# A change to a kernel

A Trainium2 kernel in raw Bass. Each change is traced through the code before it is run; then its result is given, and at the end why.

## The inputs

From the reference program:

~~~python
kernel_name = 'mk_vit_tower_postln_d1_tok_img256_r4_e53fb5'
~~~

The reference program's inputs, by name, type and shape:

~~~text
x: float32 [4, 64, 56, 56]
L0_tok_W1: float32 [576, 64]
L0_tok_b1: float32 [64]
L0_tok_W2: float32 [64, 576]
L0_tok_b2: float32 [576]
L0_tok_W3: float32 [576, 64]
L0_tok_b3: float32 [64]
L0_attn_edge_index: int32 [2, 16384]
L0_attn_edge_attr: float32 [16384, 3]
L0_attn_Wq: float32 [64, 64]
L0_attn_bq: float32 [64]
L0_attn_Wk: float32 [64, 64]
L0_attn_bk: float32 [64]
L0_attn_Wv: float32 [64, 64]
L0_attn_bv: float32 [64]
L0_attn_Wo: float32 [64, 64]
L0_attn_bo: float32 [64]
L0_attn_We: float32 [3, 8]
L0_attn_be: float32 [8]
L0_ffn_gate_w: float32 [64, 16]
L0_ffn_gate_b: float32 [16]
L0_ffn_w1: float32 [16, 64, 128]
L0_ffn_b1: float32 [16, 128]
L0_ffn_w2: float32 [16, 128, 64]
L0_ffn_b2: float32 [16, 64]
L0_ffn_gamma: float32 [64]
L0_ffn_beta: float32 [64]
~~~

## The kernel

This version passes the check below. Parts that the changes do not touch are left out, as marked.

~~~python
from contextlib import ExitStack
import numpy as np
import concourse.bass as bass
from concourse import mybir
ALU = mybir.AluOpType
ACT = mybir.ActivationFunctionType
AX = mybir.AxisListType
F32 = mybir.dt.float32
BF16 = mybir.dt.bfloat16
I32 = mybir.dt.int32
U32 = mybir.dt.uint32
B, C, HW, K = 4, 64, 56, 3
N = HW * HW
PADW = HW + 2
H, HD = 8, 8
E_EDGES = 16384
EXP, FF = 16, 128
P = 128
CH = 8 * HW
NCH = N // CH
TM = CH // 4
NT = N // TM
KT = -(-N // P)
NP = KT * P
TAIL = N - (KT - 1) * P
TPC = N - TAIL
TAPS_LO = [0, 1, 2, 6, 8]
TAPS_HI = [3, 4, 5, 7]
NSLOT = len(TAPS_LO)
# ... lines 30 to 35 left out
class Steps:
    def __init__(self, eng, sem):
        self.eng, self.sem, self.base, self.n = eng, sem, 0, 0
    def loop(self, base):
        self.base, self.n = base, 0
    def __call__(self, ins):
        self.n += 1
        ins.then_inc(self.sem, 1)
        self.eng.wait_ge(self.sem, self.base + self.n)
class Core:
    def __init__(self, nc, io, out, ctx):
        self.nc, self.io, self.out, self.ctx = nc, io, out, ctx
        def keep(name, shape, dt):
            return ctx.enter_context(nc.sbuf_tensor(name, shape, dt))
        def scratch(name, shape, dt):
            return nc.dram_tensor(name, shape, dt, kind="Internal").ap()
        self.w1 = keep("tok_w1", [P, NSLOT, C], F32)
        self.w2 = keep("tok_w2", [C, NSLOT, P], F32)
# ... lines 54 to 64 stand in the diff
        self.x_tm = keep("x_token_major", [TM, B * NT, C], F32)
        self.values = keep("values", [P, B * H, KT, HD + 1], F32)
        self.flag = keep("need_maximum", [1, 1], I32)
        self.d_qk = scratch("qk_parts", [3, 2, B * C, N], BF16)
        self.d_bias = scratch("bias_parts", [B * H, 3, NP], BF16)
        self.d_shift = scratch("shift_parts", [B * H, 3, NP], BF16)
        self.d_recip = scratch("denominator_recips", [B * H, N], F32)
        self.d_mix = scratch("mixed", [B * H, GROUPS, HD + 1, N], F32)
def setup_phase(k):
    nc, io = k.nc, k.io
    with ExitStack() as ctx:
        def sb(name, shape, dt):
            return ctx.enter_context(nc.sbuf_tensor(name, shape, dt))
        def sem(name):
            return ctx.enter_context(nc.semaphore(name))
# ... lines 80 to 82 left out
        W = KT * 2
# ... lines 84 to 104 left out
        bias = sb("key_bias", [P, KT, H], F32)
# ... lines 106 to 109 left out
        rows = sb("bias_rows", [3 * H, NP], BF16)
        zero = sb("zero_rows", [3, NP], BF16)
        ps = [ctx.enter_context(nc.psum_tensor(f"edge_ps{i}", [P, 512], F32)) for i in range(2)]
# ... lines 113 to 129 left out
        with nc.Block() as block:
            @block.sync
            def _(sp):
# ... lines 133 to 135 left out
                sp.dma_start(weight[:], io["c_weight"]).then_inc(edges_in, 16)
                sp.dma_start(we[:], io["L0_attn_We"].rearrange("a h -> (a h)").partition_broadcast(P)).then_inc(edges_in, 16)
                sp.dma_start(be[:], io["L0_attn_be"].partition_broadcast(P)).then_inc(edges_in, 16)
                def load(dst, src):
                    n_load[0] += 16
                    sp.dma_start(dst, src).then_inc(loaded, 16)
                for w, name in ((k.w1, "L0_tok_W1"), (k.w3, "L0_tok_W3")):
                    by_tap = io[name].rearrange("(c t) m -> t c m", t=K * K)
                    for s, t in enumerate(TAPS_LO):
                        load(w[0:C, s, :], by_tap[t])
                    for s, t in enumerate(TAPS_HI):
                        load(w[C:P, s, :], by_tap[t])
                load(w2raw[:], io["L0_tok_W2"])
# ... lines 149 to 162 stand in the diff
                sp.wait_ge(zeroed, 1)
                for bh in range(B * H):
                    sp.dma_start(k.d_shift[bh], zero[:]).then_inc(written, 16)
                sp.wait_ge(rowed, 1)
                for b in range(B):
                    sp.dma_start(k.d_bias[b * H:b * H + H].rearrange("h a n -> (h a) n"), rows[:]).then_inc(written, 16)
                sp.wait_ge(written, 16 * (B * H + B))
            @block.gpsimd
            def _(pool):
                nc.gpsimd.memset(zero[:], 0.0).then_inc(zeroed, 1)
                pool.wait_ge(indexed, 1)
                for t in range(KT):
                    nc.gpsimd.indirect_dma_start(
                        attr[:, t, :], None, io["L0_attn_edge_attr"],
                        bass.IndirectOffsetOnAxis(ap=edge[:, t:t + 1], axis=0)).then_inc(gathered, 16)
                pool.wait_ge(bmax_own, 1)
                nc.gpsimd.partition_all_reduce(gmax[:], bmax[:], P, bass.bass_isa.ReduceOp.max).then_inc(bmax_all, 1)
            @block.tensor
            def _(pe):
                pe.wait_ge(onehot, 1)
                for c in range(EC):
# ... lines 184 to 187 left out
                    mm = nc.tensor.matmul(ps[g % 2][:, o:o + W], onelo[:, c, :],
                                          rhs[:, c, :, :].rearrange("p h r -> p (h r)"), start=True, stop=True)
                    if c % PER == PER - 1 or c == EC - 1:
                        mm.then_inc(counted, 1)
# ... lines 192 to 197 left out
            def _(dve):
# ... lines 199 to 209 left out
                v.tensor_tensor(onelo[:], index[:].unsqueeze(1).to_broadcast([P, EC, P]),
                                tlof[:].unsqueeze(2).to_broadcast([P, EC, P]), ALU.is_equal).then_inc(onehot, 1)
# ... lines 212 to 218 left out
                step(v.tensor_tensor(keyf, keyi[:], index[:].unsqueeze(2).to_broadcast([P, EC, W]), ALU.add))
                step(v.tensor_reduce(best[:], keyf.rearrange("p c (h r) -> p h c r", r=2), AX.XY, ALU.max))
                step(v.tensor_scalar(has[:], best[:], float(KEY_BASE), None, ALU.is_ge))
                v.tensor_scalar(edge[:], best[:], float(-KEY_BASE), 0.0, ALU.add, ALU.max).then_inc(indexed, 1)
                dve.wait_ge(loaded, n_load[0])
                for s, t in enumerate(TAPS_LO):
                    step(v.tensor_copy(k.w2[:, s, 0:C], w2raw[:, t::K * K]))
                    step(v.tensor_scalar(k.b2[0:C, s:s + 1], b2raw[0:C, t:t + 1], 0.5, None, ALU.mult))
                for s, t in enumerate(TAPS_HI):
                    step(v.tensor_copy(k.w2[:, s, C:P], w2raw[:, t::K * K]))
                    step(v.tensor_scalar(k.b2[C:P, s:s + 1], b2raw[C:P, t:t + 1], 0.5, None, ALU.mult))
                step(v.memset(k.w1[C:P, NSLOT - 1, :], 0.0))
                step(v.memset(k.w2[:, NSLOT - 1, C:P], 0.0))
# ... lines 232 to 238 stand in the diff
                for a in range(3):
                    w = we[:, a * H:a * H + H].unsqueeze(1).to_broadcast([P, KT, H])
                    x = attr[:, :, a:a + 1].to_broadcast([P, KT, H])
                    step(v.tensor_tensor((term if a else bias)[:], x, w, ALU.mult))
                    if a:
                        step(v.tensor_tensor(bias[:], bias[:], term[:], ALU.add))
                step(v.tensor_tensor(bias[:], bias[:], be[:].unsqueeze(1).to_broadcast([P, KT, H]), ALU.add))
                step(v.tensor_tensor(bias[:], bias[:], has[:].unsqueeze(2).to_broadcast([P, KT, H]), ALU.mult))
                step(v.tensor_copy(masked[:], bias[:]))
                step(v.memset(masked[TAIL:P, KT - 1, :], -3.0e38))
                v.tensor_reduce(bmax[:], masked[:].rearrange("p t h -> p h t"), AX.X, ALU.max).then_inc(bmax_own, 1)
                dve.wait_ge(bmax_all, 1)
# ... lines 251 to 255 left out
                v.tensor_copy(parts[:, :, :, 2], bias[:]).then_inc(split, 1)
                dve.wait_ge(turned, 1)
                for g in range(4):
                    n = min(1024, NP - 1024 * g)
                    step(v.tensor_copy(rows[:, 1024 * g:1024 * g + n], pt[g][0:3 * H, 0:n]))
                v.memset(k.values[:], 0.0).then_inc(rowed, 1)
def tok_phase(k):
    nc, io = k.nc, k.io
    with ExitStack() as ctx:
        def sb(name, shape, dt):
            return ctx.enter_context(nc.sbuf_tensor(name, shape, dt))
        def bank(name):
            return ctx.enter_context(nc.psum_tensor(name, [P, 512], F32))
# ... lines 269 to 281 stand in the diff
        amax_b = sb("qk_abs_max_image", [P, B], F32)
        kmax = sb("k_abs_max", [C, B], F32)
        bound = sb("score_bound", [C, B], F32)
        head_sum = sb("head_sum", [C, C], F32)
        bmx = sb("bound_max", [C, 1], F32)
        bmx_all = sb("bound_max_all", [C, 1], F32)
        p_h1 = bank("p_h1")
        p_s = [bank("p_s0"), bank("p_s1")]
        p_h = bank("p_h")
        p_qk = bank("p_qk")
# ... lines 292 to 300 stand in the diff
        th_rdy = sem("tanh_ready")
        ts_rdy = sem("gated_ready")
        h_sum = sem("h_summed")
        h_rdy = sem("h_ready")
        hc_rdy = sem("h_chunk_ready")
        qk_sum = sem("qk_summed")
        hi_rdy = sem("hi_ready")
        r1_rdy = sem("rest_ready")
        mid_rdy = sem("mid_ready")
        lo_rdy = sem("lo_ready")
        stored = sem("qk_stored")
        tm_sum = sem("token_major_summed")
# ... lines 313 to 319 stand in the diff
        ball = sem("bound_shared")
        bown = sem("abs_max_ready")
        bmul = sem("bound_products_ready")
# ... lines 323 to 364 stand in the diff
            def _(pe):
                pe.sem_inc(h_sum, 1)
                pe.sem_inc(s_sum, 1)
                pe.sem_inc(qk_sum, 1)
# ... lines 369 to 422 stand in the diff
            @block.scalar
            def _(act):
                act.sem_inc(h1_rdy, 1)
# ... lines 426 to 458 stand in the diff
                dve.sem_inc(r1_rdy, 1)
                dve.sem_inc(tm_rdy, 1)
# ... lines 461 to 481 stand in the diff
                                dve.wait_ge(h_sum, it + 1)
# ... lines 483 to 509 stand in the diff
                dve.wait_ge(bown, 1)
                dve.wait_ge(kmv, 16)
                v.tensor_tensor(bound[:], amax_b[0:C, :], kmax[:], ALU.mult).then_inc(bmul, 1)
                dve.wait_ge(bsum, 1)
                v.tensor_reduce(bmx[:], p_h1[0:C, 0:B], AX.X, ALU.max).then_inc(bone, 1)
                dve.wait_ge(ball, 1)
                v.tensor_scalar(k.flag[:], bmx_all[0:1, :], SCORE_LIMIT, None, ALU.is_gt).then_inc(flagged, 1)
                dve.wait_ge(flagged, 1)
class Stage:
    LOADS = 8
    def __init__(self, k, ctx, name, n):
        nc = k.nc
# ... lines 522 to 524 left out
        self.const_in = ctx.enter_context(nc.semaphore(f"{name}_constants"))
# ... lines 526 to 529 left out
    def constants(self, sp):
        sp.wait_ge(self.cleared, 2 * len(self.q))
        for q, kk in zip(self.q, self.kk):
            sp.dma_start(q[BIAS_ROW:SHIFT_ROW, :], self.k.io["c_ones"]).then_inc(self.const_in, 16)
            sp.dma_start(kk[SHIFT_ROW:SHIFT_ROW + 3, :], self.k.io["c_ones"]).then_inc(self.const_in, 16)
    def load(self, sp, i, bh, sem):
        k = self.k
        r = 3 * HD
        for a in range(3):
            src = k.d_qk[a, 0, bass.ds(bh * HD, HD), :].unsqueeze(0).to_broadcast([3, HD, N])
            sp.dma_start(self.q[i][a * r:a * r + r, 0:N], src).then_inc(sem, 16)
            src = k.d_qk[:, 1, bass.ds(bh * HD, HD), :]
            sp.dma_start(self.kk[i][a * r:a * r + r, 0:N], src).then_inc(sem, 16)
        sp.dma_start(self.kk[i][BIAS_ROW:SHIFT_ROW, 0:N],
                     k.d_bias[bass.ds(bh, 1), :, 0:N].rearrange("o a n -> (o a) n")).then_inc(sem, 16)
        sp.dma_start(self.q[i][SHIFT_ROW:SHIFT_ROW + 3, :],
                     k.d_shift[bass.ds(bh, 1)].rearrange("o a n -> (o a) n")).then_inc(sem, 16)
def maximum_phase(k):
    nc = k.nc
    with ExitStack() as ctx:
        def sem(name):
            return ctx.enter_context(nc.semaphore(name))
        def sb(name, shape, dt):
            return ctx.enter_context(nc.sbuf_tensor(name, shape, dt))
# ... lines 554 to 556 left out
        rows = sb("shift_rows", [3 * KT, P], BF16)
        scores = ctx.enter_context(nc.psum_tensor("max_scores", [P, NCH, 512], F32))
# ... lines 559 to 565 left out
        stored = sem("max_stored")
        one = sem("max_step")
        with nc.Block() as block:
# ... lines 569 to 572 left out
            def _(sp):
                sp.sem_inc(stored, 1)
                stage.constants(sp)
                sp.wait_ge(stage.const_in, 32)
                need = sp.value_load(k.flag[0:1, 0:1], min_val=0, max_val=1)
                with sp.If(need > 0):
                    with sp.Fori(0, B * H) as bh:
# ... lines 580 to 582 left out
                        sp.dma_start(k.d_shift[bass.ds(bh, 1)].rearrange("o a (t p) -> (o a t) p", p=P),
                                     rows[:]).then_inc(stored, 16)
                    sp.wait_ge(stored, 16 * B * H + 1)
            @block.tensor
            def _(pe):
                pe.wait_ge(stage.const_in, 32)
                need = pe.value_load(k.flag[0:1, 0:1], min_val=0, max_val=1)
                with pe.If(need > 0):
                    with pe.Fori(0, B * H) as bh:
                        with pe.Fori(0, KT) as t:
                            pe.wait_ge(staged, bh * (16 * Stage.LOADS) + 16 * Stage.LOADS)
                            pe.wait_ge(reduced, bh * KT + t + 1)
                            for c in range(NCH):
                                mm = nc.tensor.matmul(scores[:, c, 0:CH], stage.q[0][:, bass.ds(t * P, P)],
                                                      stage.kk[0][:, c * CH:c * CH + CH], start=True, stop=True)
                            mm.then_inc(scored, 1)
                        pe.wait_ge(split, bh + 2)
                        pe.wait_ge(stage.const_in, 32)
# ... lines 601 to 603 left out
            def _(dve):
# ... lines 605 to 608 left out
                dve.wait_ge(stage.const_in, 32)
                need = dve.value_load(k.flag[0:1, 0:1], min_val=0, max_val=1)
                with dve.If(need > 0):
                    with dve.Fori(0, B * H) as bh:
# ... lines 613 to 624 left out
                        dve.wait_ge(stored, bh * 16 + 1)
                        dve.wait_ge(flipped, bh + 1)
                        v.tensor_copy(rows[:], turned[0:3 * KT, 0:P]).then_inc(rowed, 1)
def attention_phase(k):
    nc = k.nc
    UNIT = 2
    UNITS = (KT - 1) // UNIT
    AHEAD = 3
    RING = 6
# ... lines 634 to 642 left out
    with ExitStack() as ctx:
        def sem(name):
            return ctx.enter_context(nc.semaphore(name))
        def sb(name, shape, dt):
            return ctx.enter_context(nc.sbuf_tensor(name, shape, dt))
        def psum(name, shape):
            return ctx.enter_context(nc.psum_tensor(name, shape, F32))
# ... lines 650 to 666 left out
        stored = [sem(f"mixed_stored{i}") for i in range(2)]
        tail_clean = sem("tail_slot_zeroed")
        sums_clean = sem("sums_bank_zeroed")
        with nc.Block() as block:
            @block.gpsimd
            def _(pool):
                stage.clear()
                nc.gpsimd.memset(ptail[:], 0.0).then_inc(tail_clean, 1)
                for i in range(2):
                    nc.gpsimd.tensor_copy(vst[i][:], k.values[:, i]).then_inc(v_staged[i], 1)
# ... lines 677 to 682 left out
            def _(sp):
                sp.sem_inc(stored[0], 1)
                sp.sem_inc(stored[1], 1)
                def store(i, pair):
                    sp.wait_ge(mx_out, (pair * 2 + i) * NCH + NCH + 1)
                    for g in range(GROUPS):
                        sp.dma_start(k.d_mix[bass.ds(pair * 2 + i, 1), g].rearrange("o r n -> (o r) n"),
                                     mixed[i][32 * g:32 * g + HD + 1, :]).then_inc(stored[i], 16)
# ... lines 691 to 703 left out
            def _(pe):
                mm = nc.tensor.matmul
# ... lines 706 to 716 left out
                def mix(i, it, g):
                    if g == 0:
                        pe.wait_ge(mx_out, it + 1)
                    pe.wait_ge(e_rdy, it * UNITS + unit_of(g) + 1 + AHEAD)
                    for j in range(GROUPS):
                        t = g * GROUPS + j
                        m = mm(p_mx[32 * j:32 * j + HD + 1, 0:CH], vst[i][:, t, :], probs[:, t % (RING * UNIT), :],
                               start=(g == 0), stop=(g == BATCHES - 1))
                    m.then_inc(used, 1)
# ... lines 726 to 728 left out
                def chunk(i, c, bh, ahead):
                    it = bh * NCH + c
                    tail_scores(i, c, it)
                    for u in range(UNITS):
                        if u + AHEAD < UNITS:
                            scores(i, c, it, u + AHEAD)
                        else:
                            ahead(u + AHEAD - UNITS)
                        batches = [g for g in range(BATCHES) if unit_of(g) == u]
                        for g in batches:
                            mix(i, it, g)
                        if u == TAIL_AT:
                            tail_mix(i, it)
# ... lines 742 to 766 left out
            def _(act):
# ... lines 768 to 771 left out
                with act.Fori(0, B * H * NCH) as it:
                    for u in range(UNITS):
                        act.wait_ge(s_rdy, it * UNITS + u + 1)
                        act.wait_ge(used, it * BATCHES + freed_by(u) + SPARE)
                        at = (u % RING) * UNIT
# ... lines 777 to 793 left out
def project_phase(k):
    nc = k.nc
    SEG = N * H // P
    with ExitStack() as ctx:
        def sem(name):
            return ctx.enter_context(nc.semaphore(name))
        def sb(name, shape, dt):
            return ctx.enter_context(nc.sbuf_tensor(name, shape, dt))
# ... lines 802 to 814 left out
        hi_rdy = sem("high_sums_ready")
# ... lines 816 to 820 left out
        with nc.Block() as block:
            @block.sync
            def _(sp):
# ... lines 824 to 832 left out
                with sp.Fori(0, 2) as b:
                    for c in range(NCH):
# ... lines 835 to 838 left out
                        for half in range(2):
                            at = slice(half * C, half * C + C)
# ... lines 841 to 882 left out
            def _(pe):
                pe.sem_inc(y_sum, 1)
                with pe.Fori(0, 2) as b:
                    for c in range(NCH):
# ... lines 887 to 890 left out
                        for half in range(2):
                            at = slice(half * C, half * C + C)
# ... lines 893 to 909 left out
        self.step = Steps(nc.vector, ctx.enter_context(nc.semaphore(f"{name}_step")))
        self.eps_set = ctx.enter_context(nc.semaphore(f"{name}_eps_set"))
    def vector(self, dve, x, before=None, after=None):
        v, st, step = self.k.nc.vector, self.stat, self.step
# ... lines 914 to 951 left out
def moe_phase(k):
    nc, io = k.nc, k.io
    x_tm = k.x_tm
    NTA = B * NT
    with ExitStack() as ctx:
        def sem(name):
            return ctx.enter_context(nc.semaphore(name))
        def sb(name, shape, dt):
            return ctx.enter_context(nc.sbuf_tensor(name, shape, dt))
# ... lines 961 to 983 left out
        with ExitStack() as c1:
# ... lines 985 to 998 left out
            with nc.Block() as block:
                @block.sync
                def _(sp):
                    sp.dma_start(b1raw[:], io["L0_ffn_b1"]).then_inc(b1_in, 16)
                    def load(dst, src):
                        sp.dma_start(dst, src).then_inc(loaded, 16)
                    for half in range(2):
                        at = slice(half * C, half * C + C)
# ... lines 1007 to 1038 left out
        with ExitStack() as c2:
            def sb2(name, shape, dt):
                return c2.enter_context(nc.sbuf_tensor(name, shape, dt))
            def sem2(name):
                return c2.enter_context(nc.semaphore(name))
            xd = [sb2(f"x_doubled{i}", [TM, 4, 2, C], F32) for i in range(2)]
            rest = sb2("x_rest", [P, CH], F32)
# ... lines 1046 to 1052 left out
            gate = sb2("gate_full", [TM, NTA, EXP], F32)
# ... lines 1054 to 1057 left out
            hi_rdy = sem2("x_hi_ready")
            rest_rdy = sem2("x_rest_ready")
            mid_rdy = sem2("x_mid_ready")
            lo_rdy = sem2("x_lo_ready")
# ... lines 1062 to 1067 left out
            with nc.Block() as block:
# ... lines 1069 to 1077 left out
                def _(pe):
# ... lines 1079 to 1086 left out
                    with pe.Fori(0, NTA // 8) as it2:
                        for i in range(2):
# ... lines 1089 to 1093 left out
                            for j in range(4):
                                at = bass.ds(it * CH + j * TM, TM)
# ... lines 1096 to 1100 left out
                def _(act):
                    a = nc.scalar.activation
                    with act.Fori(0, NTA // 8) as it2:
                        for i in range(2):
                            it = it2 * 2 + i
                            act.wait_ge(flipped, it + 2)
                            at = bass.ds(it * CH, CH)
# ... lines 1108 to 1112 left out
                def _(dve):
# ... lines 1114 to 1118 left out
                    with dve.Fori(0, NTA // 8) as it2:
                        for i in range(2):
                            it = it2 * 2 + i
                            at = bass.ds(it * CH, CH)
# ... lines 1123 to 1157 left out
        with ExitStack() as c3:
            def sb3(name, shape, dt):
                return c3.enter_context(nc.sbuf_tensor(name, shape, dt))
# ... lines 1161 to 1181 left out
            h_sum = sem3("hid_summed")
            h_rdy = sem3("hid_ready")
# ... lines 1184 to 1202 left out
            with nc.Block() as block:
# ... lines 1204 to 1235 left out
                def _(pe):
# ... lines 1237 to 1239 left out
                    mm = nc.tensor.matmul
# ... lines 1241 to 1248 left out
                    def first(it, i, e):
                        at = bass.ds(it * CH, CH)
# ... lines 1251 to 1274 left out
                    def chunk(it, i, has_prev, has_next):
                        for e in range(0, EXP, 2):
                            if e + 2 < EXP:
                                first(it, i, e + 2)
                                first(it, i, e + 3)
                            elif has_next:
                                first(it + 1, 1 - i, 0)
                                first(it + 1, 1 - i, 1)
                            if e == 0:
                                biases(it, i)
                            second(it, e)
                            if e == 2 and has_prev:
                                fold_halves(it - 1)
                            if e == 8 and has_next:
                                flip_gates(it + 1)
# ... lines 1290 to 1299 left out
                def _(act):
# ... lines 1301 to 1324 left out
                    def chunk(it, i, prev, prev2, has_next):
                        for e in range(EXP):
                            relu(it, e)
                            if e == 1 and prev:
                                take_sums(it - 1)
                            if e == 4 and prev2:
                                square(1, it - 2)
                            if e == 7 and prev2:
                                root(1, it - 2)
                            if e == 11 and prev:
                                square(0, it - 1)
                            if e == 13 and prev:
                                root(0, it - 1)
                            if e == 11 and has_next:
                                take_gates(it + 1, 1 - i)
# ... lines 1340 to 1354 left out
                def _(dve):
# ... lines 1356 to 1393 left out
                    def chunk(it, prev, prev2):
                        for e in range(EXP):
                            gate_hidden(it, e)
                            if prev2:
                                if e == 0:
                                    total(1, it - 2)
                                if e == 1:
                                    mean(1, it - 2)
                                if e == 2:
                                    subtract_mean(1, it - 2)
                                if e == 5:
                                    total_squares(1, it - 2)
                                if e == 8:
                                    reciprocal(1, it - 2)
                                if e == 9:
                                    multiply(1, it - 2)
                            if prev:
                                if e == 6:
                                    add_residual(it - 1)
                                if e == 7:
                                    total(0, it - 1)
                                if e == 8:
                                    mean(0, it - 1)
                                if e == 10:
                                    subtract_mean(0, it - 1)
                                if e == 12:
                                    total_squares(0, it - 1)
                                if e == 14:
                                    reciprocal(0, it - 1)
                                if e == 15:
                                    multiply(0, it - 1)
# ... lines 1425 to 1468 left out
    arrays, io = {}, {}
# ... lines 1470 to 1472 left out
        io[name] = nc.dram_tensor(f"in_{name}", a.shape, mybir.dt.from_np(a.dtype), kind="ExternalInput").ap()
# ... lines 1474 to 1477 left out
~~~

## The check

Each version is built for the chip and then run in the instruction-level simulator with its race detector on. The run must end, and the outputs must be finite and agree with the reference within bounds. A version can fail by a data race, a semaphore race, a deadlock, NaN or inf, wrong values, a read of memory that it has not written, or a refusal by the build. The simulator fills memory that was never written with NaN and refuses most reads of bytes that still belong to an earlier tile. The race detector takes semaphore waits and drains, with what follows from them, as order. Queue order serves between TensorE's matmuls and transposes, except in the row-tile case below; on another engine it does not order a compute instruction's write after an earlier compute instruction's read, whatever the distance. It also counts as data races, when nothing orders them, two engines on one PSUM bank and 32-partition quadrant, reads included; two matmuls from different row tiles of one tiling mode into one bank and quadrant; and two Pool instructions in which different Q7 cores both read or both write the same 16 partitions, the cores being counted from each operand's start partition. A wait on an engine's compute instruction covers its earlier compute instructions. Most reads of SBUF or PSUM bytes last written under another tensor's name are refused, padding included.

## Change 1, to the kernel above

~~~diff
--- before.py
+++ after.py
@@ -54,11 +54,12 @@
         self.w3 = keep("tok_w3", [P, NSLOT, C], F32)
         self.b1 = keep("tok_b1", [C, 1], F32)
         self.b2 = keep("tok_b2_half", [P, NSLOT], F32)
-        self.b3 = keep("tok_b3", [C, 1], F32)
-        self.wqk = keep("attn_wqk", [C, 2 * C], F32)
+        self.b3 = keep("tok_b3", [P, 1], F32)
+        self.wqk = keep("attn_wqk", [P, 2 * C], F32)
         self.bqk = keep("attn_bqk", [2 * C, 1], F32)
-        self.wv = keep("attn_wv_bv", [C + 1, C], F32)
-        self.eye_bo = keep("eye_bo", [C + 1, C], F32)
+        self.wv = keep("attn_wv", [P, C], F32)
+        self.bv = keep("attn_bv", [P, C], F32)
+        self.bo = keep("attn_bo", [TM, C], F32)
         self.wo = keep("attn_wo", [P, C], F32)
         self.ident = keep("ident", [P, P], F32)
         self.ident_bf = keep("ident_bf", [P, P], BF16)
@@ -149,14 +150,13 @@
                 for half in range(2):
                     load(b2raw[half * C:half * C + C, :], io["L0_tok_b2"].rearrange("(c t) -> c t", t=K * K))
                 load(k.b1[:], io["L0_tok_b1"].unsqueeze(1))
-                load(k.b3[:], io["L0_tok_b3"].unsqueeze(1))
+                load(k.b3[C:P, :], io["L0_tok_b3"].unsqueeze(1))
                 for i, s in enumerate("qk"):
-                    load(k.wqk[:, i * C:i * C + C], io["L0_attn_W" + s])
+                    load(k.wqk[C:P, i * C:i * C + C], io["L0_attn_W" + s])
                     load(k.bqk[i * C:i * C + C, :], io["L0_attn_b" + s].unsqueeze(1))
-                load(k.wv[0:C, :], io["L0_attn_Wv"])
-                load(k.wv[C:C + 1, :], io["L0_attn_bv"].unsqueeze(0))
-                load(k.eye_bo[0:C, :], io["c_ident"][0:C, 0:C])
-                load(k.eye_bo[C:C + 1, :], io["L0_attn_bo"].unsqueeze(0))
+                load(k.wv[C:P, :], io["L0_attn_Wv"])
+                load(k.bv[:], io["L0_attn_bv"].partition_broadcast(P))
+                load(k.bo[:], io["L0_attn_bo"].partition_broadcast(TM))
                 for half in range(2):
                     load(k.wo[half * C:half * C + C, :], io["L0_attn_Wo"])
                 load(k.ident[:], io["c_ident"])
@@ -232,7 +232,7 @@
                 step(v.memset(k.w3[C:P, NSLOT - 1, :], 0.0))
                 step(v.memset(k.b2[C:P, NSLOT - 1:NSLOT], 0.0))
                 step(v.tensor_scalar(k.w3[:], k.w3[:], 0.5, None, ALU.mult))
-                step(v.tensor_scalar(k.wqk[:, 0:C], k.wqk[:, 0:C], float(HD) ** -0.5, None, ALU.mult))
+                step(v.tensor_scalar(k.wqk[C:P, 0:C], k.wqk[C:P, 0:C], float(HD) ** -0.5, None, ALU.mult))
                 step(v.tensor_scalar(k.bqk[0:C, :], k.bqk[0:C, :], float(HD) ** -0.5, None, ALU.mult))
                 step(v.tensor_copy(k.ident_bf[:], k.ident[:]))
                 dve.wait_ge(gathered, 16 * KT)
@@ -269,13 +269,13 @@
         def sem(name):
             return ctx.enter_context(nc.semaphore(name))
         raw = sb("image", [P, N], F32)
-        pad_row = sb("padded_and_a_row_on", [P, PADW, PADW], F32)
-        pad_col = sb("padded_and_a_column_on", [P, PADW, PADW], F32)
+        pad_row = [sb(f"padded_and_a_row_on{i}", [P, PADW, PADW], F32) for i in range(2)]
+        pad_col = [sb(f"padded_and_a_column_on{i}", [P, PADW, PADW], F32) for i in range(2)]
         h1 = sb("hidden", [C, CH], F32)
         th = sb("gate_tanh", [P, 2, CH], F32)
         ts = sb("gated_taps", [P, NSLOT, CH], F32)
-        hT = sb("h_chunk", [C + 1, CH], F32)
-        hTb = sb("h_image", [C + 1, NP], F32)
+        hT = sb("h_chunk", [P, CH], F32)
+        hTb = sb("h_image", [P, NP], F32)
         part = sb("qk_parts_chunk", [P, 3, CH], BF16)
         rest = sb("qk_rest", [P, CH], F32)
         amax = sb("qk_abs_max", [P, B * NCH], F32)
@@ -292,9 +292,11 @@
         p_tm = bank("p_tm")
         p_v = [bank("p_v0"), bank("p_v1")]
         img_in = sem("image_loaded")
-        pad_zero = sem("padding_zeroed")
-        padded = sem("image_padded")
-        dve_pad = sem("image_padded_dve")
+        zero_pool = sem("padding_zeroed_pool")
+        zero_dve = sem("padding_zeroed_dve")
+        pad_act = sem("first_image_padded_act")
+        pad_dve = sem("first_image_padded_dve")
+        pad_pool = sem("image_padded_pool")
         h1_sum = sem("hidden_summed")
         h1_rdy = sem("hidden_ready")
         s_sum = sem("gate_summed")
@@ -313,7 +315,6 @@
         tm_rdy = sem("token_major_ready")
         v_sum = sem("values_summed")
         v_rdy = sem("values_ready")
-        step_s = sem("ones_set")
         am_rdy = sem("abs_max_of_chunk_ready")
         kmv = sem("k_max_moved")
         bsum = sem("bounds_summed")
@@ -323,42 +324,85 @@
         bone = sem("bound_of_heads_ready")
         const_in = sem("head_sum_loaded")
         flagged = sem("flag_ready")
+        ones = sem("ones_set")
         NV = -(-KT // 8)
+        LAST = B * NCH - 1
+        PIECES = 4 * NCH
         def window(buf, c, tap):
             ki, kj = tap // K, tap % K
             return buf[:, bass.ds(c * 8 + ki, 8), kj:kj + HW]
-        SLOT_BUF = [pad_row] * 3 + [pad_col, pad_row]
+        def slot_buf(b, s):
+            return (pad_col if s == 3 else pad_row)[b % 2]
+        def shifted(b, r, rows):
+            at = bass.ds(r + 1, rows)
+            return ((pad_row[b % 2][0:C, at, 1:HW + 1], slice(0, C)),
+                    (pad_row[b % 2][C:P, bass.ds(r, rows), 1:HW + 1], slice(C, P)),
+                    (pad_col[b % 2][0:C, at, 1:HW + 1], slice(0, C)),
+                    (pad_col[b % 2][C:P, at, 0:HW], slice(C, P)))
+        def image_chunks(eng, b, chunk):
+            first = 2 if b == 0 else 1
+            for c in range(first):
+                chunk(c, c + b * NCH, min(2, c + b * NCH))
+            with eng.Fori(first, NCH - 1) as c:
+                chunk(c, c + b * NCH, 2)
+            chunk(NCH - 1, b * NCH + NCH - 1, 2)
+        image = raw[:].rearrange("p (r c) -> p r c", r=HW)
         with nc.Block() as block:
             @block.sync
             def _(sp):
                 sp.sem_inc(stored, 1)
-                sp.dma_start(head_sum[:], io["c_head_sum"]).then_inc(const_in, 16)
-                with sp.Fori(0, B) as b:
-                    sp.wait_ge(padded, b * 2 + 2)
-                    sp.wait_ge(dve_pad, b * 2 + 2)
+                def load(b):
                     for half in range(2):
                         sp.dma_start(raw[half * C:half * C + C, :],
                                      io["x"][b].rearrange("c h w -> c (h w)")).then_inc(img_in, 16)
-                    with sp.Fori(0, NCH) as c:
-                        it = b * NCH + c
-                        sp.wait_ge(lo_rdy, it + 2)
-                        for j in range(3):
-                            for i in range(2):
-                                sp.dma_start(k.d_qk[j, i, bass.ds(b * C, C), bass.ds(c * CH, CH)],
-                                             part[i * C:i * C + C, j, :]).then_inc(stored, 16)
+                load(0)
+                sp.dma_start(head_sum[:], io["c_head_sum"]).then_inc(const_in, 16)
+                sp.wait_ge(pad_act, 2)
+                sp.wait_ge(pad_dve, 2)
+                load(1)
+                def store(b, c):
+                    sp.wait_ge(lo_rdy, c + b * NCH + 2)
+                    for j in range(3):
+                        for i in range(2):
+                            sp.dma_start(k.d_qk[j, i, b * C:b * C + C, bass.ds(c * CH, CH)],
+                                         part[i * C:i * C + C, j, :]).then_inc(stored, 16)
+                for b in range(B):
+                    with sp.Fori(0, NCH - 2) as c:
+                        store(b, c)
+                    if b + 2 < B:
+                        sp.wait_ge(pad_pool, (b + 1) * PIECES)
+                        load(b + 2)
+                    store(b, NCH - 2)
+                    store(b, NCH - 1)
                 sp.wait_ge(bown, 1)
                 sp.dma_start(kmax[:], amax_b[C:P, :]).then_inc(kmv, 16)
                 sp.wait_ge(stored, 16 * 6 * B * NCH + 1)
             @block.gpsimd
             def _(pool):
                 pool.sem_inc(lo_rdy, 1)
-                step = Steps(pool, padded)
-                step(nc.gpsimd.memset(pad_row[:], 0.0))
-                step(nc.gpsimd.memset(hTb[C:C + 1, :], 1.0))
-                with pool.Fori(0, B * NCH) as it:
+                nc.gpsimd.memset(pad_row[0][:], 0.0).then_inc(zero_pool, 1)
+                nc.gpsimd.memset(pad_row[1][:], 0.0).then_inc(zero_pool, 1)
+                nc.gpsimd.memset(pad_col[1][:], 0.0).then_inc(zero_pool, 1)
+                pool.wait_ge(zero_pool, 3)
+                def low_part(it):
                     pool.wait_ge(stored, it * 96 + 1)
                     pool.wait_ge(mid_rdy, it + 1)
                     nc.gpsimd.tensor_tensor(part[:, 2, :], rest[:], part[:, 1, :], ALU.subtract).then_inc(lo_rdy, 1)
+                    pool.wait_ge(lo_rdy, it + 2)
+                for b in range(B):
+                    if b + 1 < B:
+                        pool.wait_ge(img_in, b * 32 + 64)
+                        pool.wait_ge(h_sum, b * NCH + 1)
+                    def chunk(c, it, age):
+                        if b + 1 < B:
+                            for dst, at in shifted(b + 1, c * 8, 8):
+                                nc.gpsimd.tensor_copy(dst, image[at, bass.ds(c * 8, 8), :]).then_inc(pad_pool, 1)
+                            pool.wait_ge(pad_pool, b * PIECES + c * 4 + 4)
+                        if age == 2:
+                            low_part(it - 2)
+                    image_chunks(pool, b, chunk)
+                low_part(LAST - 1)
+                low_part(LAST)
                 pool.wait_ge(bone, 1)
                 nc.gpsimd.partition_all_reduce(bmx_all[:], bmx[:], C, bass.bass_isa.ReduceOp.max).then_inc(ball, 1)
             @block.tensor
@@ -369,54 +413,65 @@
                 pe.sem_inc(tm_sum, 1)
                 pe.sem_inc(v_sum, 1)
                 mm = nc.tensor.matmul
-                pe.wait_ge(step_s, 1)
-                with pe.Fori(0, B) as b:
-                    with pe.Fori(0, NCH) as c:
-                        it = b * NCH + c
-                        pe.wait_ge(padded, b * 2 + 4)
-                        pe.wait_ge(dve_pad, b * 2 + 4)
-                        pe.wait_ge(h1_rdy, it + 1)
+                def hidden(b, c, s):
+                    m = mm(p_h1[0:C, 0:CH], k.w1[:, s, :], window(slot_buf(b, s), c, TAPS_LO[s]),
+                           start=(s == 0), stop=(s == NSLOT - 1))
+                    if s == NSLOT - 1:
+                        m.then_inc(h1_sum, 1)
+                def gate(it, s):
+                    if s == 0:
+                        pe.wait_ge(h1_rdy, it + 2)
+                    pe.wait_ge(th_rdy, it * NSLOT + max(0, s - 1) + 1)
+                    mm(p_s[s % 2][:, 0:CH], k.w2[:, s, :], h1[:], start=True, stop=True).then_inc(s_sum, 1)
+                def mix(it, s):
+                    if s == 0:
+                        pe.wait_ge(h_rdy, it + 1)
+                    pe.wait_ge(ts_rdy, it * NSLOT + s + 2)
+                    m = mm(p_h[C:P, 0:CH], k.w3[:, s, :], ts[:, s, :], start=(s == 0), stop=(s == NSLOT - 1))
+                    if s == NSLOT - 1:
+                        m.then_inc(h_sum, 1)
+                def products(it):
+                    pe.wait_ge(hc_rdy, it + 1)
+                    pe.wait_ge(r1_rdy, it + 1)
+                    mm(p_qk[:, 0:CH], k.wqk[C:P, :], hT[C:P, :], start=True, stop=True).then_inc(qk_sum, 1)
+                    pe.wait_ge(tm_rdy, it + 1)
+                    for j in range(4):
+                        m = mm(p_tm[0:TM, j * C:j * C + C], hT[C:P, j * TM:j * TM + TM], k.ident[C:P, C:P],
+                               start=True, stop=True)
+                    m.then_inc(tm_sum, 1)
+                pe.wait_ge(pad_act, 2)
+                pe.wait_ge(pad_dve, 2)
+                for s in range(NSLOT):
+                    hidden(0, 0, s)
+                for b in range(B):
+                    def chunk(c, it, age):
+                        last = isinstance(c, int) and c == NCH - 1
+                        gate(it, 0)
+                        gate(it, 1)
                         for s in range(NSLOT):
-                            i = mm(p_h1[0:C, 0:CH], k.w1[:, s, :], window(SLOT_BUF[s], c, TAPS_LO[s]),
-                                   start=(s == 0), stop=(s == NSLOT - 1))
-                        i.then_inc(h1_sum, 1)
-                        pe.wait_ge(h1_rdy, it + 2)
-                        def gate(s):
-                            pe.wait_ge(th_rdy, it * NSLOT + max(0, s - 1) + 1)
-                            mm(p_s[s % 2][:, 0:CH], k.w2[:, s, :], h1[:], start=True, stop=True).then_inc(s_sum, 1)
-                        def mix(s):
-                            if s == 0:
-                                pe.wait_ge(h_rdy, it + 1)
-                            pe.wait_ge(ts_rdy, it * NSLOT + s + 2)
-                            i = mm(p_h[0:C, 0:CH], k.w3[:, s, :], ts[:, s, :],
-                                   start=(s == 0), stop=(s == NSLOT - 1))
-                            if s == NSLOT - 1:
-                                i.then_inc(h_sum, 1)
-                        gate(0)
-                        gate(1)
-                        for s in range(2, NSLOT):
-                            gate(s)
-                            mix(s - 2)
-                        mix(NSLOT - 2)
-                        mix(NSLOT - 1)
-                        pe.wait_ge(hc_rdy, it + 1)
-                        pe.wait_ge(r1_rdy, it + 1)
-                        mm(p_qk[:, 0:CH], k.wqk[:], hT[0:C, :], start=True, stop=True).then_inc(qk_sum, 1)
-                        pe.wait_ge(tm_rdy, it + 1)
-                        for j in range(4):
-                            i = mm(p_tm[0:TM, j * C:j * C + C], hT[:, j * TM:j * TM + TM], k.eye_bo[:],
-                                   start=True, stop=True)
-                        i.then_inc(tm_sum, 1)
+                            if s + 2 < NSLOT:
+                                gate(it, s + 2)
+                            if not last:
+                                hidden(b, c + 1, s)
+                            elif b + 1 < B:
+                                if s == 0:
+                                    pe.wait_ge(pad_pool, (b + 1) * PIECES)
+                                hidden(b + 1, 0, s)
+                            mix(it, s)
+                        if age:
+                            products(it - 1)
+                    image_chunks(pe, b, chunk)
                     pe.wait_ge(h_rdy, b * NCH + NCH + 1)
                     for t in range(KT):
                         g = t // 8
                         if t % 8 == 0:
                             pe.wait_ge(v_rdy, b * NV + max(0, g - 1) + 1)
                         m = min(P, N - t * P)
-                        i = mm(p_v[g % 2][0:m, (t % 8) * C:(t % 8) * C + C], hTb[:, t * P:t * P + m], k.wv[:],
+                        i = mm(p_v[g % 2][0:m, (t % 8) * C:(t % 8) * C + C], hTb[C:P, t * P:t * P + m], k.wv[C:P, :],
                                start=True, stop=True)
                         if t % 8 == 7 or t == KT - 1:
                             i.then_inc(v_sum, 1)
+                products(LAST)
                 pe.wait_ge(bmul, 1)
                 pe.wait_ge(const_in, 16)
                 mm(p_h1[0:C, 0:B], head_sum[:], bound[:], start=True, stop=True).then_inc(bsum, 1)
@@ -426,33 +481,43 @@
                 act.sem_inc(th_rdy, 1)
                 act.sem_inc(h_rdy, 1)
                 a = nc.scalar.activation
-                with act.Fori(0, B) as b:
-                    act.wait_ge(img_in, b * 32 + 32)
-                    act.wait_ge(h_sum, b * NCH + 1)
-                    act.wait_ge(padded, 2)
-                    x = raw[:].rearrange("p (r c) -> p r c", r=HW)
-                    a(pad_row[0:C, 1:HW + 1, 1:HW + 1], x[0:C], ACT.Copy).then_inc(padded, 1)
-                    a(pad_row[C:P, 0:HW, 1:HW + 1], x[C:P], ACT.Copy).then_inc(padded, 1)
-                    with act.Fori(0, NCH) as c:
-                        it = b * NCH + c
+                act.wait_ge(img_in, 32)
+                act.wait_ge(zero_pool, 1)
+                for dst, at in shifted(0, 0, HW)[0:2]:
+                    a(dst, image[at], ACT.Copy).then_inc(pad_act, 1)
+                def take_h(b, c, it):
+                    act.wait_ge(h_sum, it + 2)
+                    act.wait_ge(qk_sum, it + 1)
+                    act.wait_ge(tm_sum, it + 1)
+                    act.wait_ge(v_sum, b * NV + 1)
+                    a(hT[C:P, :], p_h[C:P, 0:CH], ACT.Identity, bias=k.b3[C:P, :]).then_inc(hc_rdy, 1)
+                    a(hTb[C:P, bass.ds(c * CH, CH)], p_h[C:P, 0:CH], ACT.Identity, bias=k.b3[C:P, :]).then_inc(h_rdy, 1)
+                def high_part(it):
+                    act.wait_ge(qk_sum, it + 2)
+                    act.wait_ge(stored, it * 96 + 1)
+                    act.wait_ge(am_rdy, it + 1)
+                    a(part[:, 0, :], p_qk[:, 0:CH], ACT.Identity, bias=k.bqk[:]).then_inc(hi_rdy, 1)
+                for b in range(B):
+                    def chunk(c, it, age):
                         act.wait_ge(h1_sum, it + 1)
                         act.wait_ge(s_sum, it * NSLOT + 1)
                         a(h1[:], p_h1[0:C, 0:CH], ACT.Relu, bias=k.b1[:]).then_inc(h1_rdy, 1)
+                        if isinstance(c, int) and c == 0:
+                            if b:
+                                take_h(b - 1, NCH - 1, it - 1)
+                        else:
+                            take_h(b, c - 1, it - 1)
                         for s in range(NSLOT):
                             act.wait_ge(s_sum, it * NSLOT + s + 2)
                             act.wait_ge(ts_rdy, it * NSLOT + max(0, s - 1) + 1)
                             a(th[:, s % 2, :], p_s[s % 2][:, 0:CH], ACT.Tanh, bias=k.b2[:, s:s + 1],
                               scale=0.5).then_inc(th_rdy, 1)
-                        act.wait_ge(h_sum, it + 2)
-                        act.wait_ge(qk_sum, it + 1)
-                        act.wait_ge(tm_sum, it + 1)
-                        act.wait_ge(v_sum, b * NV + 1)
-                        a(hT[0:C, :], p_h[0:C, 0:CH], ACT.Identity, bias=k.b3[:]).then_inc(hc_rdy, 1)
-                        a(hTb[0:C, bass.ds(c * CH, CH)], p_h[0:C, 0:CH], ACT.Identity, bias=k.b3[:]).then_inc(h_rdy, 1)
-                        act.wait_ge(qk_sum, it + 2)
-                        act.wait_ge(stored, it * 96 + 1)
-                        act.wait_ge(am_rdy, it + 1)
-                        a(part[:, 0, :], p_qk[:, 0:CH], ACT.Identity, bias=k.bqk[:]).then_inc(hi_rdy, 1)
+                            if s == 2 and age == 2:
+                                high_part(it - 2)
+                    image_chunks(act, b, chunk)
+                take_h(B - 1, NCH - 1, LAST)
+                high_part(LAST - 1)
+                high_part(LAST)
             @block.vector
             def _(dve):
                 dve.sem_inc(ts_rdy, 1)
@@ -461,21 +526,33 @@
                 dve.sem_inc(v_rdy, 1)
                 dve.sem_inc(am_rdy, 1)
                 v = nc.vector
-                v.memset(hT[C:C + 1, :], 1.0).then_inc(step_s, 1)
-                v.memset(k.values[:, :, 0:KT - 1, HD], 1.0).then_inc(step_s, 1)
-                v.memset(k.values[0:TAIL, :, KT - 1, HD], 1.0).then_inc(step_s, 1)
-                v.memset(pad_col[:], 0.0).then_inc(dve_pad, 2)
-                dve.wait_ge(dve_pad, 2)
-                with dve.Fori(0, B) as b:
-                    dve.wait_ge(img_in, b * 32 + 32)
-                    dve.wait_ge(h_sum, b * NCH + 1)
-                    x = raw[:].rearrange("p (r c) -> p r c", r=HW)
-                    v.tensor_copy(pad_col[0:C, 1:HW + 1, 1:HW + 1], x[0:C]).then_inc(dve_pad, 1)
-                    v.tensor_copy(pad_col[C:P, 1:HW + 1, 0:HW], x[C:P]).then_inc(dve_pad, 1)
-                    with dve.Fori(0, NCH) as c:
-                        it = b * NCH + c
-                        dve.wait_ge(dve_pad, b * 2 + 4)
-                        dve.wait_ge(padded, b * 2 + 4)
+                v.memset(pad_col[0][:], 0.0).then_inc(zero_dve, 1)
+                dve.wait_ge(zero_dve, 1)
+                dve.wait_ge(img_in, 32)
+                for dst, at in shifted(0, 0, HW)[2:4]:
+                    v.tensor_copy(dst, image[at]).then_inc(pad_dve, 1)
+                v.memset(k.values[:, :, 0:KT - 1, HD], 1.0).then_inc(ones, 1)
+                v.memset(k.values[0:TAIL, :, KT - 1, HD], 1.0).then_inc(ones, 1)
+                def take_products(it):
+                    dve.wait_ge(tm_sum, it + 2)
+                    v.tensor_tensor(k.x_tm[:, bass.ds(it * 4, 4), :], p_tm[0:TM, 0:4 * C].rearrange(
+                        "p (t c) -> p t c", c=C), k.bo[:].unsqueeze(1).to_broadcast([TM, 4, C]), ALU.add).then_inc(tm_rdy, 1)
+                    dve.wait_ge(hi_rdy, it + 1)
+                    dve.wait_ge(lo_rdy, it + 1)
+                    v.scalar_tensor_tensor(out=rest[:], in0=p_qk[:, 0:CH], scalar=k.bqk[:], in1=part[:, 0, :],
+                                           op0=ALU.add, op1=ALU.subtract).then_inc(r1_rdy, 1)
+                    dve.wait_ge(stored, it * 96 + 1)
+                    dve.wait_ge(r1_rdy, it + 2)
+                    v.tensor_copy(part[:, 1, :], rest[:]).then_inc(mid_rdy, 1)
+                    v.tensor_reduce(amax[:, bass.ds(it, 1)], part[:, 0, :], AX.X, ALU.max,
+                                    apply_absolute_value=True).then_inc(am_rdy, 1)
+                for b in range(B):
+                    if b == 0:
+                        dve.wait_ge(pad_act, 2)
+                        dve.wait_ge(pad_dve, 2)
+                    else:
+                        dve.wait_ge(pad_pool, b * PIECES)
+                    def chunk(c, it, age):
                         for s in range(NSLOT):
                             dve.wait_ge(th_rdy, it * NSLOT + s + 2)
                             if s == 0:
@@ -483,27 +560,21 @@
                             v.scalar_tensor_tensor(
                                 out=ts[:, s, :].rearrange("p (r c) -> p r c", r=8),
                                 in0=th[:, s % 2, :].rearrange("p (r c) -> p r c", r=8), scalar=1.0,
-                                in1=window(SLOT_BUF[s], c, TAPS_LO[s]), op0=ALU.add,
+                                in1=window(slot_buf(b, s), c, TAPS_LO[s]), op0=ALU.add,
                                 op1=ALU.mult).then_inc(ts_rdy, 1)
-                        dve.wait_ge(tm_sum, it + 2)
-                        v.tensor_copy(k.x_tm[:, bass.ds(it * 4, 4), :].rearrange("p t c -> p (t c)"),
-                                      p_tm[0:TM, 0:4 * C]).then_inc(tm_rdy, 1)
-                        dve.wait_ge(hi_rdy, it + 1)
-                        dve.wait_ge(lo_rdy, it + 1)
-                        v.scalar_tensor_tensor(out=rest[:], in0=p_qk[:, 0:CH], scalar=k.bqk[:], in1=part[:, 0, :],
-                                               op0=ALU.add, op1=ALU.subtract).then_inc(r1_rdy, 1)
-                        dve.wait_ge(stored, it * 96 + 1)
-                        dve.wait_ge(r1_rdy, it + 2)
-                        v.tensor_copy(part[:, 1, :], rest[:]).then_inc(mid_rdy, 1)
-                        v.tensor_reduce(amax[:, bass.ds(it, 1)], part[:, 0, :], AX.X, ALU.max,
-                                        apply_absolute_value=True).then_inc(am_rdy, 1)
+                        if age == 2:
+                            take_products(it - 2)
+                    image_chunks(dve, b, chunk)
                     for g in range(NV):
                         dve.wait_ge(v_sum, b * NV + g + 2)
                         n = min(8, KT - 8 * g)
                         m = P if n == 8 else TAIL
-                        v.tensor_copy(
-                            k.values[0:m, bass.ds(b * H, H), 8 * g:8 * g + n, 0:HD],
-                            p_v[g % 2][0:m, 0:n * C].rearrange("p (t h d) -> p h t d", h=H, d=HD)).then_inc(v_rdy, 1)
+                        out = k.values[0:m, b * H:b * H + H, 8 * g:8 * g + n, 0:HD]
+                        bias = k.bv[0:m, :].rearrange("p (h d) -> p h d", d=HD).unsqueeze(2).to_broadcast([m, H, n, HD])
+                        v.tensor_tensor(out, p_v[g % 2][0:m, 0:n * C].rearrange("p (t h d) -> p h t d", h=H, d=HD),
+                                        bias, ALU.add).then_inc(v_rdy, 1)
+                take_products(LAST - 1)
+                take_products(LAST)
                 dve.wait_ge(am_rdy, B * NCH + 1)
                 v.tensor_reduce(amax_b[:], amax[:].rearrange("p (b c) -> p b c", c=NCH), AX.X,
                                 ALU.max).then_inc(bown, 1)
~~~

### Trace

1. The diff in order.
 - Core: `b3`, `wqk`, `wv` become [P, …]. `eye_bo` goes, and `bv`, `bo` arrive.
 - Setup: loads move to partitions C:P, `bv` and `bo` are broadcast, and the `wqk` scaling covers C:P.
 - tok_phase buffers: `pad_row` and `pad_col` are doubled, `hT` and `hTb` become [P, …], and the pad semaphores are renamed.
 - SP: unrolled images, with `load(b + 2)` ahead of the last two stores.
 - Pool: pads image b+1 in four pieces a chunk, and runs `low_part` two chunks late.
 - PE: `hidden` runs a chunk ahead, `products` a chunk late.
 - ACT: `take_h` one late, `high_part` two late.
 - DVE: `take_products` two late, biases added on the way out of PSUM.

2. Constants: NCH=7, CH=448, KT=25, NV=4, NSLOT=5, LAST=27, PIECES=28. The pads grow by 2·13,456 bytes. The large residents are `x_tm` 28,672, `values` 28,800, `raw` 12,544, pads 53,824, `hTb` 12,800, `ts` 8,960, and about 20 KB more. That is near 165 KB, far from 208 KiB. PSUM still uses eight banks.

3. Are the moved operands legal and written? `k.b3`, `k.wqk`, `k.wv` are read only at C:P, the loaded half. `hT` and `hTb` are written by ACT at C:P from `p_h[C:P]`, so start partitions agree. `hTb` columns past N are not read, since `m = min(P, N - t * P)`. The identity is `k.ident[C:P, C:P]`, the correct 64×64 block. `k.bv` and `k.bo` are fully loaded. The DVE adds have one PSUM input each, and the values add has three free dimensions (h, t, d). At g=3, n=1 and m=64, matching the 64 rows written.

4. Row tiles: `p_qk`, `p_tm` and `p_v` now all take K=64 from partitions 64–127, so each bank sees one row tile. `p_s` takes only row 0. `p_h` takes K=128. `p_h1` takes K=128 and, after `bmul`, one K=64 product, which is another tiling mode and long ordered. The four `start=True` matmuls in `p_tm` clear bits, not data, as the Trainium skill's PSUM page states, and none accumulates.

5. Padding geometry: for r=0, 8, …, 48 `shifted` writes the same rows and columns as the whole-image copies, r+1 or r, so seven chunks cover 56 rows. The borders stay zero: Pool clears `pad_row[0]`, `pad_row[1]`, `pad_col[1]` and waits `zero_pool` 3; ACT waits 1 for the first; DVE clears `pad_col[0]` and waits `zero_dve` 1.

6. Can Pool overwrite a pad still read? For b=1 it writes pads 0 after `h_sum >= 8`. The initial 1 plus seven mixes means all of image 0 is mixed. Each mix waited `ts_rdy`, so the DVE reads are done, and the hidden matmuls of image 0 precede on PE. For b=2 the value is 15, the same argument. Readers of the new pads: PE waits `pad_pool >= (b + 1) * PIECES` before `hidden(b + 1, 0, 0)`, DVE waits `b * PIECES`. Closed both ways.

7. `raw`: load(1) follows `pad_act` 2 and `pad_dve` 2; load(2) follows `pad_pool` 28, load(3) 56. Pool waits `img_in` 64, 96, 128, each the full sum of the loads issued by then, so no partial count meets it.

8. Q7 cores: pieces at C:P use cores 0–3 on partitions 64–127, while `low_part` uses cores 4–7 there. Does anything separate them? After the pieces comes `pool.wait_ge(pad_pool, b * PIECES + c * 4 + 4)`, and after `low_part` comes `pool.wait_ge(lo_rdy, it + 2)`. The memsets are separated by `zero_pool`. The final all-reduce follows the last `lo_rdy` wait. The order between the pieces and `low_part` is present.

9. First trips. `hidden(0,0)` gives `h1_sum` 1; relu 0 gives `h1_rdy` 2; gate(0,0) waits 2. `hidden(0,1)` writes `p_h1` after that wait, so the relu read is finished. Gate s=2 needs `th_rdy` 2, i.e. tanh 0. mix(0,0) needs `h_rdy` 1, the initial value. In chunk 1 ACT runs relu 1 (`h1_sum` 2), then take_h(0) on `h_sum` 2, `qk_sum` 1, `tm_sum` 1, `v_sum` 1. PE products(0) waits `hc_rdy` 1, `r1_rdy` 1, `tm_rdy` 1.

10. A middle trip, it=10. ACT take_h(9) needs `qk_sum` 10, made by products(8) at the end of PE chunk 9. products(9) at the end of chunk 10 needs `r1_rdy` 10, made by take_products(8) in DVE chunk 10. That needs `hi_rdy` 9 from high_part(8) in ACT chunk 10 at s=2, and `lo_rdy` 9 from low_part(7) in Pool chunk 9. high_part(8) needs `stored` 769, i.e. store(7), whose `lo_rdy` 9 is already due. No cycle.

11. Image boundary, b=0 to 1. PE chunk 6 waits `pad_pool` 28. Pool's chunk-6 copies follow only low_part(3), fed by DVE chunk 5. Then PE waits `h_rdy` 8: ACT take_h(6) comes after relu 7, which needs `h1_sum` 8 from `hidden(1, 0, 4)`, issued in PE chunk 6. Values then run against DVE's `v_rdy`, DVE having taken products(4). SP's load(2) follows store 4, which needs `lo_rdy` 6 from low_part(4) in Pool chunk 6; Pool's wait for `img_in` 96 comes after that. Store 5 needs low_part(5), in Pool chunk 7 after load(2). A cycle was suspected here, but placing the load before the last two stores opens it.

12. Last trip. take_h(27) needs `qk_sum` 28 from products(26) in PE chunk 27. `h_rdy` 29 then frees the values. products(27) needs `r1_rdy` 28 from take_products(26), after DVE's values; high_part(26) follows take_h(27) and needs `stored` 2497, store(25), from low_part(25) in Pool chunk 27. low_part(26), (27) and high_part(27) follow in turn. `am_rdy` reaches 29, as waited.

13. Reuse across engines. `hT` is rewritten after `qk_sum` and `tm_sum` it+1; `hTb` after `v_sum` b·4+1. `rest` after `lo_rdy` it+1; `part[:, 1, :]` after `stored`; `part[:, 0, :]` after `stored` and `am_rdy`. `p_qk` is rewritten after `r1_rdy`, which follows `hi_rdy`, so neither ACT nor DVE still reads that bank. `ts` waits `h_sum`; `th` waits `ts_rdy`. The `ones` memsets touch column HD only, disjoint from 0:HD.

14. Whether left-out later code names `eye_bo` cannot be read here, and nothing printed does. The riskiest new access is Pool's write of the alternate pads, closed by `pool.wait_ge(h_sum, b * NCH + 1)` with the `pad_pool` waits of the readers. The forecast is a pass.

Verdict before the run: it passes the check (chance of passing: 87 in 100).

### Result

The version passed the check.

## Why change 1 passed

A near version failed with a data race:

~~~text
RaceCondition: Serialization hazard (Pool instruction with Q7 core 0 reading SBUF partitions 64-79 then Pool instruction with Q7 core 4 reading SBUF partitions 64-79): the earlier instruction is Pool instruction #47 and engine Pool is only synchronized with Pool instructions through #35 when the current instruction issues; two Q7 cores both reading, or both writing, the same 16 SBUF partitions at the same time can corrupt data and hang the Pool engine (seen on trn2 hardware). Make the Pool engine wait for the earlier instruction's completion before it issues the current one.
Earlier instruction:
[cut]
~~~

From that version to this one (the hunks that bear on the fault; one other is left out):

~~~diff
--- before.py
+++ after.py
@@ -386,4 +389,5 @@
                     pool.wait_ge(mid_rdy, it + 1)
                     nc.gpsimd.tensor_tensor(part[:, 2, :], rest[:], part[:, 1, :], ALU.subtract).then_inc(lo_rdy, 1)
+                    pool.wait_ge(lo_rdy, it + 2)
                 for b in range(B):
                     if b + 1 < B:
@@ -394,4 +398,5 @@
                             for dst, at in shifted(b + 1, c * 8, 8):
                                 nc.gpsimd.tensor_copy(dst, image[at, bass.ds(c * 8, 8), :]).then_inc(pad_pool, 1)
+                            pool.wait_ge(pad_pool, b * PIECES + c * 4 + 4)
                         if age == 2:
                             low_part(it - 2)
~~~

The riskiest place is the Pool queue, where `low_part` now alternates with the pad copies. A copy whose source is `image[at, …]` with `at = slice(C, P)` starts at partition 64, so core 0 reads partitions 64-79. `low_part` reads `rest[:]` and `part[:, 1, :]` from start 0, so core 4 reads 64-79.

The rule comes from the message: two Q7 cores reading, or writing, the same 16 partitions need a wait on the earlier instruction. The Trainium skill's GPSIMD page says likewise that consecutive Pool instructions are no barrier between cores.

The near version lacked both Pool waits, and its message names core 0 then core 4 on 64-79: likely a C:P copy followed by `low_part`. `pool.wait_ge(pad_pool, b * PIECES + c * 4 + 4)` closes that direction. `pool.wait_ge(lo_rdy, it + 2)` closes the reverse, `low_part` followed by the next chunk's copies. Its absence alone was not run. The existing `stored` and `mid_rdy` waits in `low_part` did not cover the copies just issued.

Before the change, ACT and DVE did the padding, and Pool's loop held only `low_part`, whose operands all start at partition 0.

The trace in hindsight. Step 8 decided it: it gives the copies at C:P cores 0–3 and `low_part` cores 4–7 on partitions 64–127, and names both waits. Recounted, chunk 0 of image 0 waits `pad_pool` 4 and chunk 6 waits 28, which is every copy issued by then; `low_part(0)` waits `lo_rdy` 2, the initial 1 plus its own. Steps 9 to 12 also recount: `stored` 769 and 2497, `r1_rdy` 10 and 28, `am_rdy` 29. Step 14 named one thing resting on left-out lines, whether later code uses `eye_bo`; the pass settles that for the build. The row-tile reasoning of step 4 drew no complaint in the simulator, which settles nothing about the chip.

To carry over. When a change moves partition-offset copies onto Pool beside full-width Pool instructions, count the Q7 cores from each operand's start partition and look for a Pool wait between them in both directions.
